# A change to a kernel

A Trainium2 kernel in raw Bass. Each change is traced through the code before it is run; then its result is given, and at the end why.

## The kernel

This version passes the check below.

~~~python
from contextlib import ExitStack
import concourse.bass as bass
from concourse import mybir
F32 = mybir.dt.float32
F32R = mybir.dt.float32r
U32 = mybir.dt.uint32
ALU = mybir.AluOpType
ACT = mybir.ActivationFunctionType
P = 128
BATCH = 512
FIELDS = 32
EMB = 64
D1 = 256
CTX = 16
H1, H2 = 512, 256
BT = BATCH // P
CHUNKS = FIELDS // 2
TILES = [(c, i) for c in range(CHUNKS) for i in range(2 * c + 1)]
NT = len(TILES)
GROUPS = NT // 2
COLS = 4
SLOTS = 16
WIN = COLS * SLOTS
WINS = NT // WIN
KS = 8
SLICES = NT // KS
K_RAW = 2
K_RING = 10
POOL_FROM = 16
POOL_LEAD = 40
T_RING = 3
LEAD = 4
E_RING = 3
G_RING = 4
LATE = SLICES - 8
CTX_ROWS = 96
PROD_RING = 4
def pair_index(i, j):
    return i * FIELDS - i * (i + 1) // 2 + (j - i - 1)
def last_group(c):
    return ((c + 1) ** 2 - 1) // 2
def plan():
    steps, slices, chunks = [], 0, 0
    for g in range(GROUPS):
        room = (2 * g - KS) // KS + K_RING
        while chunks < CHUNKS and chunks * chunks - min(LEAD, max(0, 2 * chunks - 2)) <= 2 * g + 1:
            while slices < min(POOL_FROM, room, 2 + 3 * chunks):
                steps.append(("split", slices))
                slices += 1
            steps.append(("fields", chunks))
            chunks += 1
        while slices < SLICES and KS * slices <= 2 * g + 1 + KS:
            steps.append(("split", slices))
            slices += 1
        steps.append(("group", g))
        if g % 4 == 3 and slices < min(SLICES, room, max(POOL_FROM, (2 * g + POOL_LEAD) // KS)):
            steps.append(("split", slices))
            slices += 1
    return steps
def build(nc, ids, tables, kern, w_pairs, b_int, ctx_rows, w_ctx_rows, w1, b1, w2, b2, w3, ident, selector, out):
    steps = plan()
    with ExitStack() as ctx:
        def sb(name, shape, dt=F32):
            return ctx.enter_context(nc.sbuf_tensor(name, shape, dt))
        def sem(name):
            return ctx.enter_context(nc.semaphore(name))
        ids_sb = sb("ids_sb", [P, BT, FIELDS], U32)
        gathered = sb("gathered", [P, G_RING, BT, 2 * EMB])
        x_split = sb("x_split", [P, FIELDS, BATCH], F32R)
        partner = sb("partner", [P, E_RING, BATCH])
        k_raw = sb("k_raw", [P, K_RAW, KS * P])
        k_hi = sb("k_hi", [P, K_RING, KS, P], F32R)
        k_lo = sb("k_lo", [P, K_RING, KS, P], F32R)
        prod = sb("prod", [P, PROD_RING, 2, BATCH])
        pair_sums = sb("pair_sums", [P, WINS, BATCH])
        ident_sb = sb("ident_sb", [P, P])
        sel_sb = sb("sel_sb", [P, 2 * 32 - 2])
        w_pairs_sb = sb("w_pairs_sb", [P, WINS, D1])
        ctx_split = sb("ctx_split", [CTX_ROWS, BATCH], F32R)
        w_ctx_split = sb("w_ctx_split", [CTX_ROWS, H1], F32R)
        w1_sb = gathered[:, 0:2].rearrange("p r t n -> p (r t n)").rearrange("p (k n) -> p k n", n=H1)
        w2_sb = gathered[:, 2:4].rearrange("p r t n -> p (r t n)").rearrange("p (k n) -> p k n", n=H2)
        w3_sb = sb("w3_sb", [P, H2 // P])
        b_int_sb = sb("b_int_sb", [P, D1 // P])
        b1_sb = sb("b1_sb", [P, H1 // P])
        b2_sb = sb("b2_sb", [P, H2 // P])
        y_sb = sb("y_sb", [1, BATCH])
        h1_sb = prod[:, 0:2].rearrange("p a b n -> p (a b) n")
        h2_sb = prod[:, 2]
        ctx_raw, w_ctx_raw = prod[0:CTX_ROWS, 3, 0], prod[0:CTX_ROWS, 3, 1]
        def late(s, n):
            return [k[:, s % K_RING].rearrange("p k m -> p (k m)").rearrange("p (a n) -> p a n", n=n)
                    for k in (k_hi, k_lo)]
        w1_hi, w1_lo = late(LATE, H1)
        wp_hi, wp_lo = late(LATE + 1, D1)
        sums_hi, sums_lo = zip(*(late(LATE + 2 + k, BATCH) for k in range(2)))
        z_hi, z_lo = late(LATE + 4, BATCH)
        t_ps = ctx.enter_context(nc.psum_tensor("t_ps", [P, T_RING, 2, BATCH], F32))
        tp_ps = ctx.enter_context(nc.psum_tensor("tp_ps", [P, BATCH], F32))
        sum_ps = ctx.enter_context(nc.psum_tensor("sum_ps", [P, BATCH], F32))
        ids_in = sem("ids_in")
        ident_in = sem("ident_in")
        top_in = sem("top_in")
        ctx_in = sem("ctx_in")
        ctx_rounded = sem("ctx_rounded")
        ctx_ready = sem("ctx_ready")
        late_rounded = sem("late_rounded")
        late_ready = sem("late_ready")
        last_rounded = sem("last_rounded")
        last_ready = sem("last_ready")
        z_rounded = sem("z_rounded")
        late_in = sem("late_in")
        raw_in = [sem(f"raw_in{r}") for r in range(K_RAW)]
        rows_in = [sem(f"rows_in{r}") for r in range(G_RING)]
        k_rounded = sem("k_rounded")
        k_ready_v = sem("k_ready_v")
        k_ready_p = sem("k_ready_p")
        def wait_split(engine, s):
            if s < POOL_FROM:
                engine.wait_ge(k_ready_v, s + 1)
            else:
                engine.wait_ge(k_ready_p, s - POOL_FROM + 1)
        turned = sem("turned")
        high_ready = sem("high_ready")
        low_ready = sem("low_ready")
        partner_ready = sem("partner_ready")
        t_ready = sem("t_ready")
        prod_ready = sem("prod_ready")
        prod_used = sem("prod_used")
        window_kept = sem("window_kept")
        z_done = sem("z_done")
        z_kept = sem("z_kept")
        h1_done = sem("h1_done")
        h1_kept_a = sem("h1_kept_a")
        h1_kept_v = sem("h1_kept_v")
        h2_done = sem("h2_done")
        h2_kept_a = sem("h2_kept_a")
        h2_kept_v = sem("h2_kept_v")
        y_done = sem("y_done")
        y_kept = sem("y_kept")
        stored = sem("stored")
        block = ctx.enter_context(nc.Block())
        TOP = [(w_pairs_sb[:], w_pairs),
               (w3_sb[:], w3), (b_int_sb[:], b_int), (b1_sb[:], b1), (b2_sb[:], b2)]
        n_top = 16 * len(TOP)
        def late_splits():
            yield w1_hi, w1_lo, w1_sb
            yield wp_hi, wp_lo, w_pairs_sb[:]
            yield sums_hi[0], sums_lo[0], pair_sums[:, 0:2]
            yield sums_hi[1][:, 0:1], sums_lo[1][:, 0:1], pair_sums[:, 2:3]
        @block.sync
        def _(sp):
            sp.dma_start(ids_sb[:], ids.bitcast(U32).rearrange("(t p) f -> p t f", p=P)).then_inc(ids_in, 16)
            sp.dma_start(ident_sb[:], ident).then_inc(ident_in, 16)
            sp.dma_start(sel_sb[:], selector).then_inc(ident_in, 16)
            sp.dma_start(ctx_raw, ctx_rows).then_inc(ctx_in, 16)
            sp.dma_start(w_ctx_raw, w_ctx_rows).then_inc(ctx_in, 16)
            for s in range(SLICES):
                if s >= K_RAW:
                    wait_split(sp, s - K_RAW)
                for half in range(2):
                    sp.dma_start(k_raw[half * EMB:(half + 1) * EMB, s % K_RAW, :],
                                 kern[:, s * KS * P:(s + 1) * KS * P]).then_inc(raw_in[s % K_RAW], 16)
                if s == K_RAW:
                    for dst, src in TOP:
                        sp.dma_start(dst, src).then_inc(top_in, 16)
            sp.wait_ge(turned, CHUNKS)
            sp.dma_start(w1_sb, w1[0:D1].rearrange("(k p) n -> p k n", p=P)).then_inc(late_in, 16)
            sp.dma_start(w2_sb, w2.rearrange("(k p) n -> p k n", p=P)).then_inc(late_in, 16)
            sp.wait_ge(y_kept, 1)
            sp.dma_start(out.rearrange("b a -> a b"), y_sb[:]).then_inc(stored, 16)
            sp.wait_ge(stored, 16)
        @block.gpsimd
        def _(pool):
            pool.wait_ge(ids_in, 16)
            def gather(c):
                if c >= G_RING:
                    pool.wait_ge(turned, c - G_RING + 1)
                for f in range(2):
                    for t in range(BT):
                        pool.indirect_dma_start(
                            gathered[:, c % G_RING, t, f * EMB:(f + 1) * EMB], None, tables[2 * c + f],
                            bass.IndirectOffsetOnAxis(ap=ids_sb[:, t, 2 * c + f:2 * c + f + 1], axis=0),
                        ).then_inc(rows_in[c % G_RING], 16)
            for c in range(G_RING - 1):
                gather(c)
            for kind, n in steps:
                if kind == "fields" and n + G_RING - 1 < CHUNKS:
                    gather(n + G_RING - 1)
                if kind == "split" and n >= POOL_FROM:
                    pool.wait_ge(k_rounded, n + 1)
                    hi = k_hi[:, n % K_RING].rearrange("p k m -> p (k m)")
                    lo = k_lo[:, n % K_RING].rearrange("p k m -> p (k m)")
                    pool.tensor_tensor(lo, k_raw[:, n % K_RAW, :], hi.bitcast(F32), ALU.subtract).then_inc(k_ready_p, 1)
            for n, (hi, lo, whole) in enumerate(late_splits()):
                pool.wait_ge(late_rounded, n + 1)
                pool.tensor_tensor(lo, whole, hi.bitcast(F32), ALU.subtract).then_inc(late_ready, 1)
        @block.tensor
        def _(pe):
            def turn(c):
                if c == 0:
                    pe.wait_ge(ident_in, 32)
                pe.wait_ge(rows_in[c % G_RING], 2 * BT * 16 * (c // G_RING + 1))
                if c >= 1:
                    pe.wait_ge(high_ready, 2 * c)
                for t in range(BT):
                    mm = pe.transpose(tp_ps[:, t * P:(t + 1) * P], gathered[:, c % G_RING, t], ident_sb[:])
                mm.then_inc(turned, 1)
            def products(g):
                if g >= T_RING:
                    pe.wait_ge(prod_ready, g - T_RING + 1)
                for h in range(2):
                    t = 2 * g + h
                    c, i = TILES[t]
                    s, k = t // KS, t % KS
                    if t % KS == 0:
                        wait_split(pe, s)
                    if i == 0 or (i == 1 and h == 0):
                        pe.wait_ge(low_ready, 2 * c + 2)
                    pe.matmul(t_ps[:, g % T_RING, h, :], k_hi[:, s % K_RING, k, :], x_split[:, i, :], start=True, stop=False)
                    mm = pe.matmul(t_ps[:, g % T_RING, h, :], k_lo[:, s % K_RING, k, :], x_split[:, i, :],
                                   start=False, stop=True)
                mm.then_inc(t_ready, 1)
            def reduce(q):
                w, k = q // SLOTS, q % SLOTS
                pe.wait_ge(prod_ready, 2 * q + 2)
                if k == 0 and w >= 1:
                    pe.wait_ge(window_kept, w)
                for j in range(COLS):
                    t = COLS * q + j
                    mm = pe.matmul(sum_ps[32 * j:32 * j + 32, :], sel_sb[:, 30 - 2 * k:62 - 2 * k],
                                   prod[:, (t // 2) % PROD_RING, t % 2, :], start=(k == 0), stop=(k == SLOTS - 1),
                                   tile_position=(0, 32 * j))
                mm.then_inc(prod_used, 1)
            for kind, n in steps:
                if kind == "fields":
                    turn(n)
                if kind == "group":
                    products(n)
                    if n % 2 == 1 and n >= 3:
                        reduce((n - 3) // 2)
            def three(out, w_hi, w_lo, x_hi, x_lo, start, stop):
                pe.matmul(out, w_hi, x_hi, start=start, stop=False)
                pe.matmul(out, w_hi, x_lo, start=False, stop=False)
                return pe.matmul(out, w_lo, x_hi, start=False, stop=stop)
            z_ps = t_ps[:, (GROUPS - 3) % T_RING]
            def z_windows(windows):
                for m in range(D1 // P):
                    for w in windows:
                        cols = slice(m * P, (m + 1) * P)
                        mm = three(z_ps[:, m, :], wp_hi[:, w, cols], wp_lo[:, w, cols], sums_hi[w // 2][:, w % 2, :],
                                   sums_lo[w // 2][:, w % 2, :], start=(w == 0), stop=(w == WINS - 1))
                    if w == WINS - 1:
                        mm.then_inc(z_done, 1)
            pe.wait_ge(late_ready, 4)
            pe.wait_ge(prod_ready, GROUPS - 2)
            z_windows(range(WINS - 1))
            reduce(GROUPS // 2 - 1)
            h1_ps = [t_ps[:, g % T_RING, h, :] for g in (GROUPS - 2, GROUPS - 1) for h in range(2)]
            pe.wait_ge(ctx_ready, 2)
            for n in range(H1 // P):
                pe.matmul(h1_ps[n], w_ctx_split[:, n * P:(n + 1) * P], ctx_split[:], start=True, stop=False)
            pe.wait_ge(last_ready, 1)
            z_windows([WINS - 1])
            for n, m in [(0, 0), (1, 0), (0, 1), (1, 1), (2, 0), (2, 1), (3, 0), (3, 1)]:
                if n == 0:
                    pe.wait_ge(z_kept, m + 1)
                cols = slice(n * P, (n + 1) * P)
                mm = three(h1_ps[n], w1_hi[:, m, cols], w1_lo[:, m, cols], z_hi[:, m, :], z_lo[:, m, :],
                           start=False, stop=(m == 1))
                if m == 1:
                    mm.then_inc(h1_done, 1)
            h2_ps = [tp_ps[:], sum_ps[:]]
            for m in range(H1 // P):
                pe.wait_ge(h1_kept_a if m % 2 == 0 else h1_kept_v, m // 2 + 1)
                for n in range(H2 // P):
                    mm = pe.matmul(h2_ps[n], w2_sb[:, m, n * P:(n + 1) * P], h1_sb[:, m, :],
                                   start=(m == 0), stop=(m == H1 // P - 1))
                    if m == H1 // P - 1:
                        mm.then_inc(h2_done, 1)
            for m in range(H2 // P):
                pe.wait_ge(h2_kept_a if m == 0 else h2_kept_v, 1)
                mm = pe.matmul(z_ps[0:1, 0, :], w3_sb[:, m:m + 1], h2_sb[:, m, :], start=(m == 0),
                               stop=(m == H2 // P - 1))
            mm.then_inc(y_done, 1)
        @block.scalar
        def _(act):
            def keep_window(w):
                act.wait_ge(prod_used, SLOTS * (w + 1))
                act.copy(pair_sums[:, w, :], sum_ps[:]).then_inc(window_kept, 1)
            act.wait_ge(ctx_in, 32)
            act.copy(ctx_split[:], ctx_raw).then_inc(ctx_rounded, 1)
            act.copy(w_ctx_split[:], w_ctx_raw).then_inc(ctx_rounded, 1)
            for kind, n in steps:
                if kind == "split":
                    act.wait_ge(raw_in[n % K_RAW], 32 * (n // K_RAW + 1))
                    if n >= K_RING:
                        act.wait_ge(t_ready, (n - K_RING + 1) * KS // 2)
                    act.copy(k_hi[:, n % K_RING].rearrange("p k m -> p (k m)"), k_raw[:, n % K_RAW, :]).then_inc(k_rounded, 1)
                if kind == "fields":
                    act.wait_ge(turned, n + 1)
                    if n >= E_RING:
                        act.wait_ge(prod_ready, last_group(n - E_RING) + 1)
                    act.copy(partner[:, n % E_RING, :], tp_ps[:]).then_inc(partner_ready, 1)
                    for f in range(2):
                        rows = slice(f * EMB, (f + 1) * EMB)
                        act.copy(x_split[rows, 2 * n + f, :], tp_ps[rows, :]).then_inc(high_ready, 1)
                if kind == "group" and n % 2 == 1 and n >= 3 and (n - 3) // 2 % SLOTS == SLOTS - 1 and n < GROUPS - 1:
                    keep_window((n - 3) // 2 // SLOTS)
                if kind == "group" and n == LATE * KS // 2 + 20:
                    act.wait_ge(late_in, 32)
                    act.wait_ge(top_in, n_top)
                    act.wait_ge(t_ready, (LATE + 5) * KS // 2)
                    for hi, _, whole in late_splits():
                        act.copy(hi, whole).then_inc(late_rounded, 1)
            act.wait_ge(prod_used, SLOTS * WINS)
            act.copy(sums_hi[1][:, 1, :], sum_ps[:]).then_inc(last_rounded, 1)
            for m in range(2):
                act.wait_ge(z_done, m + 1)
                act.activation(z_hi[:, m, :], t_ps[:, (GROUPS - 3) % T_RING, m, :], ACT.Identity,
                               bias=b_int_sb[:, m:m + 1]).then_inc(z_rounded, 1)
            for m in (0, 2):
                act.wait_ge(h1_done, m + 1)
                act.activation(h1_sb[:, m, :], t_ps[:, (GROUPS - 2 + m // 2) % T_RING, m % 2, :], ACT.Relu,
                               bias=b1_sb[:, m:m + 1]).then_inc(h1_kept_a, 1)
            act.wait_ge(h2_done, 1)
            act.activation(h2_sb[:, 0, :], tp_ps[:], ACT.Relu, bias=b2_sb[:, 0:1]).then_inc(h2_kept_a, 1)
            act.wait_ge(y_done, 1)
            act.copy(y_sb[:], t_ps[0:1, (GROUPS - 3) % T_RING, 0, :]).then_inc(y_kept, 1)
        @block.vector
        def _(dve):
            for n, (parts, raw, row) in enumerate([(ctx_split, ctx_raw, 32), (w_ctx_split, w_ctx_raw, 64)]):
                dve.wait_ge(ctx_rounded, n + 1)
                low = parts[row:row + CTX, :]
                dve.tensor_tensor(low, raw[row:row + CTX, :], low.bitcast(F32), ALU.subtract).then_inc(ctx_ready, 1)
            for kind, n in steps:
                if kind == "split" and n < POOL_FROM:
                    dve.wait_ge(k_rounded, n + 1)
                    hi = k_hi[:, n % K_RING].rearrange("p k m -> p (k m)")
                    lo = k_lo[:, n % K_RING].rearrange("p k m -> p (k m)")
                    dve.tensor_tensor(lo, k_raw[:, n % K_RAW, :], hi.bitcast(F32), ALU.subtract).then_inc(k_ready_v, 1)
                if kind == "fields":
                    for f in range(2):
                        dve.wait_ge(high_ready, 2 * n + f + 1)
                        rows, other = slice(f * EMB, (f + 1) * EMB), slice((1 - f) * EMB, (2 - f) * EMB)
                        dve.tensor_tensor(x_split[other, 2 * n + f, :], partner[rows, n % E_RING, :],
                                          x_split[rows, 2 * n + f, :].bitcast(F32), ALU.subtract).then_inc(low_ready, 1)
                if kind == "group":
                    c0, c1 = TILES[2 * n][0], TILES[2 * n + 1][0]
                    dve.wait_ge(t_ready, n + 1)
                    if n >= PROD_RING:
                        dve.wait_ge(prod_used, (n - PROD_RING) // 2 + 1)
                    dve.wait_ge(partner_ready, c1 + 1)
                    a, b = c0 % E_RING, c1 % E_RING
                    q = partner[:, a:a + 1, :].broadcast_to([P, 2, BATCH])
                    if b == a + 1:
                        q = partner[:, a:b + 1, :]
                    if b < a:
                        q = partner[:, ::-(E_RING - 1), :]
                    dve.tensor_tensor(prod[:, n % PROD_RING], t_ps[:, n % T_RING], q, ALU.mult).then_inc(prod_ready, 1)
            dve.wait_ge(last_rounded, 1)
            dve.tensor_tensor(sums_lo[1][:, 1, :], sum_ps[:], sums_hi[1][:, 1, :].bitcast(F32),
                              ALU.subtract).then_inc(last_ready, 1)
            dve.wait_ge(top_in, n_top)
            for m in range(2):
                dve.wait_ge(z_rounded, m + 1)
                dve.scalar_tensor_tensor(out=z_lo[:, m, :], in0=t_ps[:, (GROUPS - 3) % T_RING, m, :],
                                         scalar=b_int_sb[:, m:m + 1], in1=z_hi[:, m, :].bitcast(F32), op0=ALU.add,
                                         op1=ALU.subtract).then_inc(z_kept, 1)
            for m in (1, 3):
                dve.wait_ge(h1_done, m + 1)
                dve.tensor_scalar(h1_sb[:, m, :], t_ps[:, (GROUPS - 2 + m // 2) % T_RING, m % 2, :], b1_sb[:, m:m + 1],
                                  0.0, ALU.add, ALU.max).then_inc(h1_kept_v, 1)
            dve.wait_ge(h2_done, 2)
            dve.tensor_scalar(h2_sb[:, 1, :], sum_ps[:], b2_sb[:, 1:2], 0.0, ALU.add, ALU.max).then_inc(h2_kept_v, 1)
def kernel(**inputs):
    import numpy as np
    import concourse.bacc as bacc
    from concourse.bass_utils import run_bass_kernel_spmd
    kern = np.asarray(inputs["L0_rec_kernel"])
    w = np.asarray(inputs["L0_rec_W"])
    kern_tiles = np.zeros((EMB, NT, 2, EMB), kern.dtype)
    w_pairs = np.zeros((P, WINS, D1), w.dtype)
    for t, (c, i) in enumerate(TILES):
        for h in range(2):
            j = 2 * c + h
            if i < j:
                kern_tiles[:, t, h, :] = kern[:, pair_index(i, j), :].T
                q, k = t // COLS, t // COLS % SLOTS
                w_pairs[32 * (t % COLS) + 2 * k + h, q // SLOTS, :] = w[:, pair_index(i, j)]
    def three_times(rows):
        out = np.zeros((CTX_ROWS, rows.shape[1]), rows.dtype)
        for k in range(3):
            out[32 * k:32 * k + CTX] = rows
        return out
    selector = np.zeros((P, 62), np.float32)
    selector[0:EMB, 30] = 1
    selector[EMB:P, 31] = 1
    arrays = {
        "ids": np.asarray(inputs["ids"]),
        **{f"tbl_{f}": np.asarray(inputs[f"tbl_{f}"]) for f in range(FIELDS)},
        "kern": kern_tiles.reshape(EMB, NT * P),
        "w_pairs": w_pairs,
        "b_int": np.asarray(inputs["L0_rec_b"]).reshape(-1, P).T,
        "ctx_rows": three_times(np.asarray(inputs["dense_ctx"]).T),
        "w_ctx_rows": three_times(np.asarray(inputs["W_top1"])[D1:]),
        "w1": np.asarray(inputs["W_top1"]),
        "b1": np.asarray(inputs["b_top1"]).reshape(-1, P).T,
        "w2": np.asarray(inputs["W_top2"]),
        "b2": np.asarray(inputs["b_top2"]).reshape(-1, P).T,
        "w3": np.asarray(inputs["W_top3"]).reshape(-1, P).T,
        "ident": np.eye(P, dtype=np.float32),
        "selector": selector,
    }
    nc = bacc.Bacc("TRN2", target_bir_lowering=False, num_devices=1)
    arrays = {f"in_{name}": np.ascontiguousarray(a) for name, a in arrays.items()}
    aps = {name[3:]: nc.dram_tensor(name, a.shape, mybir.dt.from_np(a.dtype), kind="ExternalInput").ap()
           for name, a in arrays.items()}
    tables = [aps.pop(f"tbl_{f}") for f in range(FIELDS)]
    out = nc.dram_tensor("out_y", (BATCH, 1), F32, kind="ExternalOutput").ap()
    build(nc, tables=tables, out=out, **aps)
    return run_bass_kernel_spmd(nc, [arrays], core_ids=[0]).results[0]["out_y"]
~~~

## The check

Each version is built for the chip and then run in the instruction-level simulator with its race detector on. The run must end, and the outputs must be finite and agree with the reference within bounds. A version can fail by a data race, a semaphore race, a deadlock, NaN or inf, wrong values, a read of memory that it has not written, or a refusal by the build. The simulator fills memory that was never written with NaN and refuses most reads of bytes that still belong to an earlier tile.

## Change 1, to the kernel above

~~~diff
--- before.py
+++ after.py
@@ -4,6 +4,7 @@
 F32 = mybir.dt.float32
 F32R = mybir.dt.float32r
 U32 = mybir.dt.uint32
+I32 = mybir.dt.int32
 ALU = mybir.AluOpType
 ACT = mybir.ActivationFunctionType
 P = 128
@@ -15,6 +16,12 @@
 H1, H2 = 512, 256
 BT = BATCH // P
 CHUNKS = FIELDS // 2
+CHUNK_ORDER = [0, 1, 8, 2, 10, 3, 4, 5, 6, 7, 9, 11, 12, 13, 14, 15]
+FIELD = [2 * k + f for k in CHUNK_ORDER for f in range(2)]
+ONE_HOT = (0, 2, 4)
+FIELDS_FIRST = [0, 2, 1]
+V_ROWS = 125
+OH_RING = 4
 TILES = [(c, i) for c in range(CHUNKS) for i in range(2 * c + 1)]
 NT = len(TILES)
 GROUPS = NT // 2
@@ -25,7 +32,7 @@
 KS = 8
 SLICES = NT // KS
 K_RAW = 2
-K_RING = 10
+K_RING = 8
 POOL_FROM = 16
 POOL_LEAD = 40
 T_RING = 3
@@ -37,17 +44,21 @@
 PROD_RING = 4
 def pair_index(i, j):
     return i * FIELDS - i * (i + 1) // 2 + (j - i - 1)
+GATHERED = [c for c in range(CHUNKS) if c not in ONE_HOT]
+FIELDS_ORDER = FIELDS_FIRST + [c for c in range(CHUNKS) if c not in FIELDS_FIRST]
 def last_group(c):
     return ((c + 1) ** 2 - 1) // 2
 def plan():
     steps, slices, chunks = [], 0, 0
     for g in range(GROUPS):
         room = (2 * g - KS) // KS + K_RING
-        while chunks < CHUNKS and chunks * chunks - min(LEAD, max(0, 2 * chunks - 2)) <= 2 * g + 1:
+        while chunks < CHUNKS and (chunks < len(FIELDS_FIRST) or
+                                   chunks * chunks - min(LEAD, max(0, 2 * chunks - 2)) <= 2 * g + 1):
             while slices < min(POOL_FROM, room, 2 + 3 * chunks):
                 steps.append(("split", slices))
                 slices += 1
-            steps.append(("fields", chunks))
+            c = FIELDS_ORDER[chunks]
+            steps.append(("one_hot" if c in ONE_HOT else "fields", c))
             chunks += 1
         while slices < SLICES and KS * slices <= 2 * g + 1 + KS:
             steps.append(("split", slices))
@@ -57,7 +68,7 @@
             steps.append(("split", slices))
             slices += 1
     return steps
-def build(nc, ids, tables, kern, w_pairs, b_int, ctx_rows, w_ctx_rows, w1, b1, w2, b2, w3, ident, selector, out):
+def build(nc, ids, ids_t, iota, pick, tables, kern, w_pairs, b_int, ctx_rows, w_ctx_rows, w1, b1, w2, b2, w3, ident, selector, out):
     steps = plan()
     with ExitStack() as ctx:
         def sb(name, shape, dt=F32):
@@ -66,6 +77,11 @@
             return ctx.enter_context(nc.semaphore(name))
         ids_sb = sb("ids_sb", [P, BT, FIELDS], U32)
         gathered = sb("gathered", [P, G_RING, BT, 2 * EMB])
+        table_raw = sb("table_raw", [V_ROWS, 2, 10 * EMB])
+        table_split = sb("table_split", [V_ROWS, 2, 10, 2 * EMB], F32R)
+        one_hot = sb("one_hot", [V_ROWS, OH_RING, BATCH], F32R)
+        iota_sb = sb("iota_sb", list(iota.shape))
+        pick_sb = sb("pick_sb", [P, 3 * EMB], F32R)
         x_split = sb("x_split", [P, FIELDS, BATCH], F32R)
         partner = sb("partner", [P, E_RING, BATCH])
         k_raw = sb("k_raw", [P, K_RAW, KS * P])
@@ -73,6 +89,7 @@
         k_lo = sb("k_lo", [P, K_RING, KS, P], F32R)
         prod = sb("prod", [P, PROD_RING, 2, BATCH])
         pair_sums = sb("pair_sums", [P, WINS, BATCH])
+        ids_raw, ids_f = pair_sums[0:V_ROWS, 0:2].bitcast(I32), pair_sums[0:V_ROWS, 2:4]
         ident_sb = sb("ident_sb", [P, P])
         sel_sb = sb("sel_sb", [P, 2 * 32 - 2])
         w_pairs_sb = sb("w_pairs_sb", [P, WINS, D1])
@@ -84,9 +101,9 @@
         b_int_sb = sb("b_int_sb", [P, D1 // P])
         b1_sb = sb("b1_sb", [P, H1 // P])
         b2_sb = sb("b2_sb", [P, H2 // P])
-        y_sb = sb("y_sb", [1, BATCH])
         h1_sb = prod[:, 0:2].rearrange("p a b n -> p (a b) n")
-        h2_sb = prod[:, 2]
+        h2_sb, y_sb = prod[:, 2], prod[0:1, 3, 0]
+        pick_raw = prod[:, 2, 0, 0:3 * EMB]
         ctx_raw, w_ctx_raw = prod[0:CTX_ROWS, 3, 0], prod[0:CTX_ROWS, 3, 1]
         def late(s, n):
             return [k[:, s % K_RING].rearrange("p k m -> p (k m)").rearrange("p (a n) -> p a n", n=n)
@@ -102,6 +119,8 @@
         ident_in = sem("ident_in")
         top_in = sem("top_in")
         ctx_in = sem("ctx_in")
+        pick_in = sem("pick_in")
+        pick_ready = sem("pick_ready")
         ctx_rounded = sem("ctx_rounded")
         ctx_ready = sem("ctx_ready")
         late_rounded = sem("late_rounded")
@@ -121,6 +140,38 @@
             else:
                 engine.wait_ge(k_ready_p, s - POOL_FROM + 1)
         turned = sem("turned")
+        table_in = [sem(f"table_in{k}") for k in range(2)]
+        table_rounded = sem("table_rounded")
+        table_ready = sem("table_ready")
+        one_hot_ready = sem("one_hot_ready")
+        one_hot_used = sem("one_hot_used")
+        rows_picked = sem("rows_picked")
+        x_kept = sem("x_kept")
+        small, before = [], 0
+        for c in [c for c in FIELDS_ORDER if c in ONE_HOT]:
+            for f in range(2):
+                per = tables[FIELD[2 * c + f]].shape[0] // V_ROWS
+                small.append((FIELD[2 * c + f], per, 0 if per == 10 else 10, before))
+                before += per
+        def splits_before(c):
+            return len([1 for kind, _ in steps[:steps.index(("one_hot", c))] if kind == "split"])
+        def small_of(c, f):
+            return 2 * [c for c in FIELDS_ORDER if c in ONE_HOT].index(c) + f
+        def wait_bank(engine, c):
+            k = FIELDS_ORDER.index(c)
+            if k >= 1:
+                last = FIELDS_ORDER[k - 1]
+                if last in ONE_HOT:
+                    engine.wait_ge(partner_ready, k)
+                else:
+                    engine.wait_ge(high_ready, 2 * GATHERED.index(last) + 2)
+        def wait_x(engine, c):
+            gathered_by = len([a for a in GATHERED if a <= c])
+            picked_by = len([a for a in ONE_HOT if a <= c])
+            if gathered_by:
+                engine.wait_ge(low_ready, 2 * gathered_by)
+            if picked_by:
+                engine.wait_ge(x_kept, 2 * picked_by)
         high_ready = sem("high_ready")
         low_ready = sem("low_ready")
         partner_ready = sem("partner_ready")
@@ -155,38 +206,63 @@
             sp.dma_start(sel_sb[:], selector).then_inc(ident_in, 16)
             sp.dma_start(ctx_raw, ctx_rows).then_inc(ctx_in, 16)
             sp.dma_start(w_ctx_raw, w_ctx_rows).then_inc(ctx_in, 16)
-            for s in range(SLICES):
+            sp.dma_start(iota_sb[:], iota).then_inc(pick_in, 16)
+            sp.dma_start(pick_raw, pick).then_inc(pick_in, 16)
+            def load_small(k):
+                field, per, _, _ = small[k]
+                if k >= 2:
+                    sp.wait_ge(table_ready, k - 1)
+                sp.dma_start(table_raw[:, k % 2, 0:per * EMB],
+                             tables[field].rearrange("(p r) e -> p (r e)", r=per)).then_inc(table_in[k % 2], 16)
+                if k >= 2:
+                    sp.wait_ge(one_hot_ready, small[k - 1][3])
+                sp.dma_start(ids_raw[:, k % 2, :], ids_t[field:field + 1, :].broadcast_to([V_ROWS, BATCH])
+                             ).then_inc(table_in[k % 2], 16)
+            def load_slice(s):
                 if s >= K_RAW:
                     wait_split(sp, s - K_RAW)
                 for half in range(2):
                     sp.dma_start(k_raw[half * EMB:(half + 1) * EMB, s % K_RAW, :],
                                  kern[:, s * KS * P:(s + 1) * KS * P]).then_inc(raw_in[s % K_RAW], 16)
-                if s == K_RAW:
+            load_small(0)
+            load_small(1)
+            slices, tables_in = 0, 2
+            for kind, n in steps:
+                if kind == "split" or kind == "one_hot":
+                    while slices < min(SLICES, n + 1 if kind == "split" else splits_before(n) + K_RAW):
+                        load_slice(slices)
+                        slices += 1
+                if kind == "one_hot":
+                    while tables_in < min(len(small), small_of(n, 1) + 3):
+                        load_small(tables_in)
+                        tables_in += 1
+                if kind == "split" and n == K_RING:
                     for dst, src in TOP:
                         sp.dma_start(dst, src).then_inc(top_in, 16)
-            sp.wait_ge(turned, CHUNKS)
+            sp.wait_ge(turned, len(GATHERED))
             sp.dma_start(w1_sb, w1[0:D1].rearrange("(k p) n -> p k n", p=P)).then_inc(late_in, 16)
             sp.dma_start(w2_sb, w2.rearrange("(k p) n -> p k n", p=P)).then_inc(late_in, 16)
             sp.wait_ge(y_kept, 1)
-            sp.dma_start(out.rearrange("b a -> a b"), y_sb[:]).then_inc(stored, 16)
+            sp.dma_start(out.rearrange("b a -> a b"), y_sb).then_inc(stored, 16)
             sp.wait_ge(stored, 16)
         @block.gpsimd
         def _(pool):
             pool.wait_ge(ids_in, 16)
-            def gather(c):
-                if c >= G_RING:
-                    pool.wait_ge(turned, c - G_RING + 1)
+            def gather(n):
+                if n >= G_RING:
+                    pool.wait_ge(turned, n - G_RING + 1)
                 for f in range(2):
+                    field = FIELD[2 * GATHERED[n] + f]
                     for t in range(BT):
                         pool.indirect_dma_start(
-                            gathered[:, c % G_RING, t, f * EMB:(f + 1) * EMB], None, tables[2 * c + f],
-                            bass.IndirectOffsetOnAxis(ap=ids_sb[:, t, 2 * c + f:2 * c + f + 1], axis=0),
-                        ).then_inc(rows_in[c % G_RING], 16)
-            for c in range(G_RING - 1):
-                gather(c)
+                            gathered[:, n % G_RING, t, f * EMB:(f + 1) * EMB], None, tables[field],
+                            bass.IndirectOffsetOnAxis(ap=ids_sb[:, t, field:field + 1], axis=0),
+                        ).then_inc(rows_in[n % G_RING], 16)
+            for n in range(G_RING - 1):
+                gather(n)
             for kind, n in steps:
-                if kind == "fields" and n + G_RING - 1 < CHUNKS:
-                    gather(n + G_RING - 1)
+                if kind == "fields" and GATHERED.index(n) + G_RING - 1 < len(GATHERED):
+                    gather(GATHERED.index(n) + G_RING - 1)
                 if kind == "split" and n >= POOL_FROM:
                     pool.wait_ge(k_rounded, n + 1)
                     hi = k_hi[:, n % K_RING].rearrange("p k m -> p (k m)")
@@ -198,14 +274,28 @@
         @block.tensor
         def _(pe):
             def turn(c):
-                if c == 0:
-                    pe.wait_ge(ident_in, 32)
-                pe.wait_ge(rows_in[c % G_RING], 2 * BT * 16 * (c // G_RING + 1))
-                if c >= 1:
-                    pe.wait_ge(high_ready, 2 * c)
+                n = GATHERED.index(c)
+                pe.wait_ge(rows_in[n % G_RING], 2 * BT * 16 * (n // G_RING + 1))
+                wait_bank(pe, c)
                 for t in range(BT):
-                    mm = pe.transpose(tp_ps[:, t * P:(t + 1) * P], gathered[:, c % G_RING, t], ident_sb[:])
+                    mm = pe.transpose(tp_ps[:, t * P:(t + 1) * P], gathered[:, n % G_RING, t], ident_sb[:])
                 mm.then_inc(turned, 1)
+            def pick_rows(c):
+                wait_bank(pe, c)
+                for f in range(2):
+                    k = small_of(c, f)
+                    _, per, _, first = small[k]
+                    pe.wait_ge(table_ready, k + 1)
+                    if f == 1:
+                        pe.wait_ge(x_kept, k)
+                    for r in range(per):
+                        pe.wait_ge(one_hot_ready, first + r + 1)
+                        pe.matmul(tp_ps[:], table_split[:, k % 2, r, :], one_hot[:, (first + r) % OH_RING, :],
+                                  start=(r == 0), stop=(r == per - 1)).then_inc(one_hot_used, 1)
+                pe.wait_ge(x_kept, k + 1)
+                pe.matmul(tp_ps[:], pick_sb[:, EMB:3 * EMB], x_split[:, 2 * c, :], start=True, stop=False)
+                pe.matmul(tp_ps[:], pick_sb[:, 0:2 * EMB], x_split[:, 2 * c + 1, :], start=False,
+                          stop=True).then_inc(rows_picked, 1)
             def products(g):
                 if g >= T_RING:
                     pe.wait_ge(prod_ready, g - T_RING + 1)
@@ -216,7 +306,7 @@
                     if t % KS == 0:
                         wait_split(pe, s)
                     if i == 0 or (i == 1 and h == 0):
-                        pe.wait_ge(low_ready, 2 * c + 2)
+                        wait_x(pe, c)
                     pe.matmul(t_ps[:, g % T_RING, h, :], k_hi[:, s % K_RING, k, :], x_split[:, i, :], start=True, stop=False)
                     mm = pe.matmul(t_ps[:, g % T_RING, h, :], k_lo[:, s % K_RING, k, :], x_split[:, i, :],
                                    start=False, stop=True)
@@ -232,9 +322,13 @@
                                    prod[:, (t // 2) % PROD_RING, t % 2, :], start=(k == 0), stop=(k == SLOTS - 1),
                                    tile_position=(0, 32 * j))
                 mm.then_inc(prod_used, 1)
+            pe.wait_ge(ident_in, 32)
+            pe.wait_ge(pick_ready, 1)
             for kind, n in steps:
                 if kind == "fields":
                     turn(n)
+                if kind == "one_hot":
+                    pick_rows(n)
                 if kind == "group":
                     products(n)
                     if n % 2 == 1 and n >= 3:
@@ -288,6 +382,8 @@
             def keep_window(w):
                 act.wait_ge(prod_used, SLOTS * (w + 1))
                 act.copy(pair_sums[:, w, :], sum_ps[:]).then_inc(window_kept, 1)
+            act.wait_ge(pick_in, 32)
+            act.copy(pick_sb[:], pick_raw).then_inc(pick_ready, 1)
             act.wait_ge(ctx_in, 32)
             act.copy(ctx_split[:], ctx_raw).then_inc(ctx_rounded, 1)
             act.copy(w_ctx_split[:], w_ctx_raw).then_inc(ctx_rounded, 1)
@@ -297,11 +393,29 @@
                     if n >= K_RING:
                         act.wait_ge(t_ready, (n - K_RING + 1) * KS // 2)
                     act.copy(k_hi[:, n % K_RING].rearrange("p k m -> p (k m)"), k_raw[:, n % K_RAW, :]).then_inc(k_rounded, 1)
+                if kind == "one_hot":
+                    for f in range(2):
+                        k = small_of(n, f)
+                        _, per, _, first = small[k]
+                        act.wait_ge(table_in[k % 2], 32 * (k // 2 + 1))
+                        if k >= 2:
+                            act.wait_ge(one_hot_used, small[k - 1][3])
+                        act.copy(ids_f[:, k % 2, :], ids_raw[:, k % 2, :])
+                        act.copy(table_split[:, k % 2, 0:per, 0:EMB],
+                                 table_raw[:, k % 2, 0:per * EMB].rearrange("p (r e) -> p r e", e=EMB)
+                                 ).then_inc(table_rounded, 1)
+                    for f in range(2):
+                        k = small_of(n, f)
+                        act.wait_ge(one_hot_used, small[k][3] + small[k][1])
+                        act.copy(x_split[:, 2 * n + f, :], tp_ps[:]).then_inc(x_kept, 1)
+                    act.wait_ge(rows_picked, small_of(n, 1) // 2 + 1)
                 if kind == "fields":
-                    act.wait_ge(turned, n + 1)
+                    act.wait_ge(turned, GATHERED.index(n) + 1)
+                if kind in ("fields", "one_hot"):
                     if n >= E_RING:
                         act.wait_ge(prod_ready, last_group(n - E_RING) + 1)
                     act.copy(partner[:, n % E_RING, :], tp_ps[:]).then_inc(partner_ready, 1)
+                if kind == "fields":
                     for f in range(2):
                         rows = slice(f * EMB, (f + 1) * EMB)
                         act.copy(x_split[rows, 2 * n + f, :], tp_ps[rows, :]).then_inc(high_ready, 1)
@@ -326,7 +440,7 @@
             act.wait_ge(h2_done, 1)
             act.activation(h2_sb[:, 0, :], tp_ps[:], ACT.Relu, bias=b2_sb[:, 0:1]).then_inc(h2_kept_a, 1)
             act.wait_ge(y_done, 1)
-            act.copy(y_sb[:], t_ps[0:1, (GROUPS - 3) % T_RING, 0, :]).then_inc(y_kept, 1)
+            act.copy(y_sb, t_ps[0:1, (GROUPS - 3) % T_RING, 0, :]).then_inc(y_kept, 1)
         @block.vector
         def _(dve):
             for n, (parts, raw, row) in enumerate([(ctx_split, ctx_raw, 32), (w_ctx_split, w_ctx_raw, 64)]):
@@ -339,9 +453,24 @@
                     hi = k_hi[:, n % K_RING].rearrange("p k m -> p (k m)")
                     lo = k_lo[:, n % K_RING].rearrange("p k m -> p (k m)")
                     dve.tensor_tensor(lo, k_raw[:, n % K_RAW, :], hi.bitcast(F32), ALU.subtract).then_inc(k_ready_v, 1)
+                if kind == "one_hot":
+                    for f in range(2):
+                        k = small_of(n, f)
+                        _, per, column, first = small[k]
+                        dve.wait_ge(table_rounded, k + 1)
+                        dve.tensor_tensor(table_split[:, k % 2, 0:per, EMB:],
+                                          table_raw[:, k % 2, 0:per * EMB].rearrange("p (r e) -> p r e", e=EMB),
+                                          table_split[:, k % 2, 0:per, 0:EMB].bitcast(F32),
+                                          ALU.subtract).then_inc(table_ready, 1)
+                        for r in range(per):
+                            if first + r >= OH_RING:
+                                dve.wait_ge(one_hot_used, first + r - OH_RING + 1)
+                            dve.tensor_scalar(one_hot[:, (first + r) % OH_RING, :], ids_f[:, k % 2, :],
+                                              iota_sb[:, column + r:column + r + 1], None,
+                                              ALU.is_equal).then_inc(one_hot_ready, 1)
                 if kind == "fields":
                     for f in range(2):
-                        dve.wait_ge(high_ready, 2 * n + f + 1)
+                        dve.wait_ge(high_ready, 2 * GATHERED.index(n) + f + 1)
                         rows, other = slice(f * EMB, (f + 1) * EMB), slice((1 - f) * EMB, (2 - f) * EMB)
                         dve.tensor_tensor(x_split[other, 2 * n + f, :], partner[rows, n % E_RING, :],
                                           x_split[rows, 2 * n + f, :].bitcast(F32), ALU.subtract).then_inc(low_ready, 1)
@@ -350,7 +479,7 @@
                     dve.wait_ge(t_ready, n + 1)
                     if n >= PROD_RING:
                         dve.wait_ge(prod_used, (n - PROD_RING) // 2 + 1)
-                    dve.wait_ge(partner_ready, c1 + 1)
+                    dve.wait_ge(partner_ready, FIELDS_ORDER.index(c1) + 1)
                     a, b = c0 % E_RING, c1 % E_RING
                     q = partner[:, a:a + 1, :].broadcast_to([P, 2, BATCH])
                     if b == a + 1:
@@ -385,9 +514,11 @@
         for h in range(2):
             j = 2 * c + h
             if i < j:
-                kern_tiles[:, t, h, :] = kern[:, pair_index(i, j), :].T
+                a, b = FIELD[i], FIELD[j]
+                pair = pair_index(min(a, b), max(a, b))
+                kern_tiles[:, t, h, :] = kern[:, pair, :].T if a < b else kern[:, pair, :]
                 q, k = t // COLS, t // COLS % SLOTS
-                w_pairs[32 * (t % COLS) + 2 * k + h, q // SLOTS, :] = w[:, pair_index(i, j)]
+                w_pairs[32 * (t % COLS) + 2 * k + h, q // SLOTS, :] = w[:, pair]
     def three_times(rows):
         out = np.zeros((CTX_ROWS, rows.shape[1]), rows.dtype)
         for k in range(3):
@@ -396,7 +527,13 @@
     selector = np.zeros((P, 62), np.float32)
     selector[0:EMB, 30] = 1
     selector[EMB:P, 31] = 1
+    row_numbers = [np.arange(V_ROWS)[:, None] * per + np.arange(per) for per in (10, 8)]
+    pick = np.zeros((P, 3 * EMB), np.float32)
+    pick[np.arange(P), EMB + np.arange(P) % EMB] = 1
     arrays = {
+        "ids_t": np.asarray(inputs["ids"]).T,
+        "iota": np.concatenate(row_numbers, axis=1).astype(np.float32),
+        "pick": pick,
         "ids": np.asarray(inputs["ids"]),
         **{f"tbl_{f}": np.asarray(inputs[f"tbl_{f}"]) for f in range(FIELDS)},
         "kern": kern_tiles.reshape(EMB, NT * P),
~~~

### Trace

1. The diff, in order.
- Constants: int32, a field permutation, `ONE_HOT`, rings, `K_RING` 10 to 8.
- `plan`: chunks 0, 2, 1 come first; "one_hot" steps appear.
- Buffers: `table_raw`, `table_split`, `one_hot`, `iota_sb`, `pick_sb`; `ids_raw`/`ids_f` alias `pair_sums`; `y_sb` and `pick_raw` alias `prod`.
- Semaphores for pick, table, one-hot and `x_kept`; helpers `small`, `wait_bank`, `wait_x`.
- Sync: `load_small`, slices loaded by step, `turned` target 13.
- Gpsimd: gathers indexed through `GATHERED`.
- Tensor: `pick_rows` writes the `tp_ps` bank.
- Scalar and vector: table split, one-hot rows, x copies, partner index.
- Host: kernel transposes, `iota`, `pick`, `ids_t`.

2. Space, in bytes per partition. `ids_sb` 512, `gathered` 8192, `x_split` 65536, `partner` 6144, `k_raw` 8192, `k_hi`+`k_lo` 65536, `prod` 16384, `pair_sums` 8192: 178688. `table_raw` 5120, `table_split` 10240, `one_hot` 8192: 202240. ident 512, sel 248, `w_pairs_sb` 4096, two ctx splits 4096, iota 72, pick 768, small biases 40: 212072. Rounding each small tensor to 32 bytes adds about 120, giving 212192. The Trainium skill's SBUF page puts about 208 KiB as usable. It fits by about 600 bytes; the margin is thin.

3. Plan at g=0: room is -1+8=7. Steps: split 0,1; one_hot 0; split 2,3,4; one_hot 2; split 5,6; fields 1; group 0. Chunk 3 enters at g=2 (5 <= 5), chunk 4 at g=6 (12 <= 13) after split 7.

4. Does sync block anyone? It issues small 0,1 and slices 0,1. At one_hot 0, `splits_before`=2, so slices 2,3 wait splits 0,1, which vector does first. `load_small(2)` waits `table_ready` 1 and the k=0 one-hots; `load_small(3)` waits the k=1 one-hots. Those need only tables 0,1. At one_hot 2, slices go to 6, waiting split 4, already earlier in the step list; small 4,5 wait for k=2,3 work, whose tables are loaded. At one_hot 4, `splits_before`=8, slice 9 waits split 7. No cycle.

5. Handshake of `pick_rows(0)`. Vector makes one-hots 0..3, then waits `one_hot_used` 1 for number 4. PE waits `one_hot_ready` first+r+1 and increments `one_hot_used` per matmul. Scalar has already rounded both tables before waiting `one_hot_used` for the f=0 total, then `x_kept` 1. PE at f=1 waits `x_kept` k=1, so `tp_ps` is not overwritten early. After f=1, `x_kept` 2 gates the two pick matmuls; `rows_picked` 1 gates the partner copy. The next user waits `partner_ready` through `wait_bank`. For chunk 2, k=3 and `x_kept` 3 is its f=0 copy; for chunk 4, k=5 likewise. After a gathered chunk the wait is both `high_ready` increments. The bank is ordered each way.

6. Is `ids_f`, whose copy has no increment, ordered for vector? The following `table_split` copy carries `table_rounded`, and the skill's tensor-engine page states the scalar queue is strict FIFO; the increment is attached to the later engine instruction, on its completion. Vector waits k+1. Ordered.

7. Reuse of slots. Table k=2 into `table_raw[0]`: `table_ready` 1 follows both readers. `table_split[0]` for k=2: scalar waits `one_hot_used` >= `small[1][3]`, every k=0 matmul; this also covers vector reads of `ids_f[0]`. The `ids_raw` load waits those one-hots too. `table_in[0]` reaches 32, then gets further increments only after scalar passed. No ambiguous wait.

8. Aliases. `pair_sums[:,0]` is first written by `keep_window(0)` after q=15, step group 33; the last ids use is before group 6. `pick_raw` in `prod` slot 2: PE waits `pick_ready` before any product, and vector writes slot 2 after `t_ready` 3. `y_sb` in `prod` slot 3 is written after `y_done`, past all reduces. `iota_sb` has no direct vector wait: scalar waits `pick_in` 32 before `ctx_rounded`, which vector waits first. Closed.

9. Partner ring: slots 0, 2, 1 for chunks 0, 2, 1. Chunk 4 into slot 1 waits `prod_ready` `last_group(1)`+1=2, tiles 0..3, all of chunk 1. `partner_ready` indices are 1, 3, 2 for chunks 0, 1, 2. Chunk 5 waits 5 groups. `wait_x`: c=1 wants `low_ready` 2 and `x_kept` 2; c=4 wants 4 and 6. Correct.

10. `K_RING`=8. Split s waits `t_ready` 4(s-7), while room admits it at g >= 4(s-7)+4. Late slots 24..28 mod 8 are 0..4; scalar waits `t_ready` 116, slices 0..28; slices 29..31 sit in 5..7. `late_in` at group 116 needs slice 31 issued, which needs split 29, forced by g=112. `keep_window(2)` is at group 97. No deadlock.

11. Gathers: 13 chunks, `gather(3)` at fields 1, up to 12 at index 9; each gives 8*16=128, the target of `turn`. `w1_sb` waits `turned` 13.

12. Values. The table's columns 0..63 are hi, 64..127 lo, so x rows hold hi then lo; `kern` is doubled on both halves. `pick_sb[:, 64:192]` sums both halves to rows 0..63, `pick_sb[:, 0:128]` to rows 64..127; both matmuls form one group. Iota p*per+r matches `"(p r) e"`. Where a > b, the roles of the kernel's two indices swap, and the transpose is dropped: right. Table sizes of 1250 or 1000 rows are not printed; `per` and the iota columns assume them.

13. Legality: 125 rows from partition 0, 512 fp32 outputs in one bank, both inputs of the subtract start at partition 0, every float32r operand is written by a compute engine at that dtype. DMAs touch no PSUM. Nothing breaks.

14. No fault was found. The riskiest new access is the reuse of `tp_ps` within `pick_rows`, closed by `pe.wait_ge(x_kept, k)`, `pe.wait_ge(x_kept, k + 1)` and `wait_bank`. The residue is the space margin of about 600 bytes and the unseen table sizes. The forecast is a pass.

Verdict before the run: it passes the check (chance of passing: 80 in 100).

### Result

The version passed the check.

## Why change 1 passed

A near version deadlocked:

~~~text
DeadlockException: Deadlock detected!
simulate(): machine quiescent with 28 timeline(s) still parked — deadlock:
  core 0 I-1885: parked on SemWait { wait: SyncWait { sync_type: semaphore, id: 115, ant_name: Some("raw_in1"), wait_mode: sem_ge_imm, wait_value: Some(32), wait_reg: None }, receive_overhead_ns: 8 }
  core 0 I-2111: parked on SemWait { wait: SyncWait { sync_type: semaphore, id: 120, ant_name: Some("k_rounded"), wait_mode: sem_ge_imm, wait_value: Some(2), wait_reg: None }, receive_overhead_ns: 7 }
[cut]
~~~

From that version to this one:

~~~diff
--- before.py
+++ after.py
@@ -154,4 +154,6 @@
                 small.append((FIELD[2 * c + f], per, 0 if per == 10 else 10, before))
                 before += per
+        def splits_before(c):
+            return len([1 for kind, _ in steps[:steps.index(("one_hot", c))] if kind == "split"])
         def small_of(c, f):
             return 2 * [c for c in FIELDS_ORDER if c in ONE_HOT].index(c) + f
@@ -217,9 +219,5 @@
                 sp.dma_start(ids_raw[:, k % 2, :], ids_t[field:field + 1, :].broadcast_to([V_ROWS, BATCH])
                              ).then_inc(table_in[k % 2], 16)
-            load_small(0)
-            load_small(1)
-            for s in range(SLICES):
-                if s >= 1 and s + 1 < len(small):
-                    load_small(s + 1)
+            def load_slice(s):
                 if s >= K_RAW:
                     wait_split(sp, s - K_RAW)
@@ -227,5 +225,17 @@
                     sp.dma_start(k_raw[half * EMB:(half + 1) * EMB, s % K_RAW, :],
                                  kern[:, s * KS * P:(s + 1) * KS * P]).then_inc(raw_in[s % K_RAW], 16)
-                if s == K_RAW:
+            load_small(0)
+            load_small(1)
+            slices, tables_in = 0, 2
+            for kind, n in steps:
+                if kind == "split" or kind == "one_hot":
+                    while slices < min(SLICES, n + 1 if kind == "split" else splits_before(n) + K_RAW):
+                        load_slice(slices)
+                        slices += 1
+                if kind == "one_hot":
+                    while tables_in < min(len(small), small_of(n, 1) + 3):
+                        load_small(tables_in)
+                        tables_in += 1
+                if kind == "split" and n == K_RING:
                     for dst, src in TOP:
                         sp.dma_start(dst, src).then_inc(top_in, 16)
~~~

The riskiest place is the order of loads on the sync queue. `load_small(2)` waits `table_ready` 1 and then all one-hots of table 0. Vector produces these in step one_hot 0, which stands after splits 0 and 1 on both scalar and vector.

The near version called `load_small(s + 1)` at s=1, before slice 1's DMA. Sync therefore waited for `table_ready` 1 with slice 1 unissued. Split 1 on scalar needs `raw_in1` at 32, which only slice 1's two DMAs give. Vector needs `k_rounded` 2 for split 1, ahead of its one_hot step. The message's two parked waits, `raw_in1` 32 and `k_rounded` 2, fit exactly. Sync's own parked wait is in the cut part, so that edge is likely, read from the code.

Here sync walks `steps`. `splits_before(n) + K_RAW` makes it issue slices 0 to 3 before tables 2 and 3, and slices up to 6 before tables 4 and 5. Their `wait_split` calls name only splits 0, 1 and then 2 to 4, all earlier in the step list.

The deciding rule comes from the code: a queue must not wait for work that stands behind a load it has yet to issue. The message confirms the deadlock.

The trace in hindsight. The forecast was right. Step 4 decided it: it ran sync's loop and found that slices 2 and 3 wait for splits 0 and 1, and that tables 2 and 3 need only tables 0 and 1. Recounted: 212072 bytes before rounding, about 600 spare after it; `late_in` reached with split 29 forced by g=112; 13 gathered chunks.

Step 6 took the queue's FIFO order to cover completion of the unsignalled `ids_f` copy; the simulator's pass does not settle that for a chip. Step 12 rested on table sizes not printed. The pass settles, for this check, the space margin and the table sizes assumed.

To carry over. When new loads with waits join an in-order DMA queue, check for each wait which steps its producer must finish first, and that every load those steps need is already issued on that queue.
